# A change to a kernel

A Trainium2 kernel in raw Bass for eight cores. Each change is traced through the code before it is run; then its result is given, and at the end why.

## The inputs

From the reference program:

~~~python
kernel_name = 'mk_adaln_d1_jaxref_1024_bcaef6'
def setup_inputs(seed: int = 0):
    np.random.seed(seed)
    _w = jnp.asarray
    def _L0_attn_setup():
        import jax, jax.numpy as jnp
        import numpy as np
        B, S, H = (8, 1024, 1024)
        HEADS = 8
        HD = H // HEADS
        LAMBDA_INIT = 0.8
        LN_EPS = 1e-05
        key = jax.random.key(seed)
        ks = jax.random.split(key, 16)
        xavier = float(np.sqrt(6.0 / (H + H)))
        inp = {'hidden_states': jax.random.normal(ks[0], (B, S, H), dtype=jnp.float32), 'Wq': jax.random.uniform(ks[1], (H, H), jnp.float32, -xavier, xavier), 'bq': jnp.zeros((H,), jnp.float32), 'Wk': jax.random.uniform(ks[2], (H, H), jnp.float32, -xavier, xavier), 'bk': jnp.zeros((H,), jnp.float32), 'Wv': jax.random.uniform(ks[3], (H, H), jnp.float32, -xavier, xavier), 'bv': jnp.zeros((H,), jnp.float32), 'Wo': jax.random.uniform(ks[4], (H, H), jnp.float32, -xavier, xavier), 'bo': jnp.zeros((H,), jnp.float32), 'lambda_q1': 0.02 * jax.random.normal(ks[5], (HD,), jnp.float32), 'lambda_k1': 0.02 * jax.random.normal(ks[6], (HD,), jnp.float32), 'lambda_q2': 0.02 * jax.random.normal(ks[7], (HD,), jnp.float32), 'lambda_k2': 0.02 * jax.random.normal(ks[8], (HD,), jnp.float32), 'ln_w': jnp.ones((H,), jnp.float32), 'ln_b': jnp.zeros((H,), jnp.float32)}
        return inp
    _L0_attn_in = _L0_attn_setup()
    def _L0_ffn_setup():
        import jax, jax.numpy as jnp
        import numpy as np
        N_EMBD = 1024
        N_STATE = 4096
        key = jax.random.key(seed)
        k_x, k_w1, k_b1, k_w2, k_b2 = jax.random.split(key, 5)
        x = jax.random.normal(k_x, (4, 2048, N_EMBD), dtype=jnp.float32)
        w1 = jax.random.normal(k_w1, (N_EMBD, N_STATE), dtype=jnp.float32) * (1.0 / np.sqrt(N_EMBD))
        b1 = jax.random.normal(k_b1, (N_STATE,), dtype=jnp.float32) * 0.02
        w2 = jax.random.normal(k_w2, (N_STATE, N_EMBD), dtype=jnp.float32) * (1.0 / np.sqrt(N_STATE))
        b2 = jax.random.normal(k_b2, (N_EMBD,), dtype=jnp.float32) * 0.02
        return {'x': x, 'w1': w1, 'b1': b1, 'w2': w2, 'b2': b2}
    _L0_ffn_in = _L0_ffn_setup()
    _L0_c = _w((lambda *s: np.random.randn(*s).astype(np.float32) * 0.05)(8, 1024))
    _L0_wmod = _w((lambda *s: np.random.randn(*s).astype(np.float32) * 0.05)(1024, 6 * 1024) * (1024 ** -0.5))
    _d = {
        "L0_attn_hidden_states": _L0_attn_in["hidden_states"],
        "L0_attn_Wq": _L0_attn_in["Wq"],
        "L0_attn_bq": _L0_attn_in["bq"],
        "L0_attn_Wk": _L0_attn_in["Wk"],
        "L0_attn_bk": _L0_attn_in["bk"],
        "L0_attn_Wv": _L0_attn_in["Wv"],
        "L0_attn_bv": _L0_attn_in["bv"],
        "L0_attn_Wo": _L0_attn_in["Wo"],
        "L0_attn_bo": _L0_attn_in["bo"],
        "L0_attn_lambda_q1": _L0_attn_in["lambda_q1"],
        "L0_attn_lambda_k1": _L0_attn_in["lambda_k1"],
        "L0_attn_lambda_q2": _L0_attn_in["lambda_q2"],
        "L0_attn_lambda_k2": _L0_attn_in["lambda_k2"],
        "L0_attn_ln_w": _L0_attn_in["ln_w"],
        "L0_attn_ln_b": _L0_attn_in["ln_b"],
        "L0_ffn_w1": _L0_ffn_in["w1"],
        "L0_ffn_b1": _L0_ffn_in["b1"],
        "L0_ffn_w2": _L0_ffn_in["w2"],
        "L0_ffn_b2": _L0_ffn_in["b2"],
        "L0_c": _L0_c,
        "L0_wmod": _L0_wmod,
    }
    _x0 = _d["L0_attn_hidden_states"]
    _d["L0_attn_hidden_states"] = jax.random.normal(jax.random.fold_in(jax.random.key(seed), 1), (8, 4096, 1024), dtype=_x0.dtype)
    del _x0
    return _d
~~~

## The kernel

This version passes the check below. Parts that the changes do not touch are left out, as marked.

~~~python
import itertools
import numpy as np
from contextlib import ExitStack
import concourse.bass as bass
import concourse.mybir as mybir
from concourse.bass_utils import run_bass_kernel_spmd
F32 = mybir.dt.float32
BF16 = mybir.dt.bfloat16
AF = mybir.ActivationFunctionType
ALU = mybir.AluOpType
AXX = mybir.AxisListType.X
B, S, H, HEADS, HD, FF = 8, 4096, 1024, 8, 128, 4096
NT = S // 128
KT = H // 128
MT = FF // 128
CW = 512
NC = S // CW
QCW = 1024
NQC = S // QCW
NSEG = HEADS * NQC
NG = NSEG * NT
EPS = 1e-5
ISQ = float(1.0 / np.sqrt(HD))
LAMBDA_INIT = 0.8
OUT_SCALE = 1.0 - LAMBDA_INIT
NEG_HALF_LN_HD = float(-0.5 * np.log(HD))
R0 = 16512
RV = R0 + 65536
RW = RV + 33024
SL = [RW + 32768, RW + 49152, RW + 65536]
EX = SL[2] + 16384
AO = EX + 6144
SQ = AO + 4096
STG = SQ + 2048
CN = STG + 16384
C_C, C_BQ, C_BK, C_LNW, C_LNB, C_B1, C_L = 0, 8, 16, 24, 32, 40, 72
ORDER = [(h, qc) for h in range(6) for qc in range(NQC)]
ORDER += [(h, qc) for qc in range(NQC) for h in (6, 7)]
AVJ = [(0, 0), (0, 129), (0, 258), (1, 0), (1, 129), (1, 258), (2, 0), (2, 129)]
TB = (2, 3, 0, 1)
LAG = 4
class Waits:
    def __init__(self, engine):
        self.engine = engine
        self.passed = {}
    def wait_ge(self, sem, value):
        if self.passed.get(sem.name, 0) < value:
            self.engine.wait_ge(sem, value)
            self.passed[sem.name] = value
def use(atoms, after, before=()):
    return list(before), list(atoms), list(after)
def proj_use(h, c, w, after):
    return use([[("proj", h, c, w, kt)] for kt in range(KT)], [("proj_out", h, c, w)] + after)
def proj_uses(h, between):
    for c in range(NC):
        yield proj_use(h, c, 0, [] if c else [("square", h, c, 0)])
        if c:
            yield use([[("norm", h, c - 1)]], [("norm_out", h, c - 1), ("square", h, c, 0)])
        yield proj_use(h, c, 1, [("square", h, c, 1)])
        yield from between.get(c, ())
    yield use([[("norm", h, NC - 1)]], [("norm_out", h, NC - 1), ("bound_a", h)])
def bound_uses(h):
    yield use([[("bound_b", h)]], [], [])
def mod2_use(j):
    load = [("mod2_load", j + 1)] if j < 7 else []
    if j < 4:
        atoms = [[("mod2", j, i, k4 + k) for k in range(4)] for i in range(4) for k4 in (0, 4)]
        return use(atoms, load + [("mod2_out", j)])
    return use([[("mod2", j, 0, kt)] for kt in range(KT)], load + [("mod2_out", j)])
def head_uses(h):
    between = {1: [mod2_use(2 * h)], 5: [mod2_use(2 * h + 1)]} if h < 4 else {}
    if h >= 1:
        between[0] = bound_uses(h + 1)
    yield from proj_uses(h + 2, between)
def fold_uses():
    for ch in range(2):
        for i in range(2):
            yield use([[("wo_fold", ch, i, kt)] for kt in range(KT)],
                      [("wo_fold_out", ch, i, n) for n in range(KT if i else 1)])
def tile_uses(t):
    def more(n, *steps):
        return list(steps) if t + n < NT else []
    def back(n, *steps):
        return list(steps) if t >= n else []
# ... lines 85 to 92 left out
FOLD_IT = 24 * NT + 14
TILE_IT = 26 * NT + 13
AT = {0: [("mod2_load", 0)], 24 * NT: [("wo_load",)],
# ... lines 96 to 104 left out
    def __init__(self, steps):
        self.steps, self.todo = steps, []
        self.atoms = self.after = None
        self.pause, self.credit, self.end = 0, 0.0, 0
    def give(self, uses, end):
        self.todo += uses
        self.end = end
    def left(self):
        return sum(len(a) for _, a, _ in self.todo) + len(self.atoms or ())
    def begin(self):
        before, self.atoms, self.after = self.todo.pop(0)
        self.atoms = list(self.atoms)
        self.steps.extend(before)
    def atom(self):
        self.steps.extend(self.atoms.pop(0))
        if not self.atoms:
            self.steps.extend(self.after)
            self.atoms = None
            self.pause = 2
# ... lines 124 to 133 left out
        for _ in range(n):
# ... lines 135 to 142 left out
    def rest(self):
        while self.todo or self.atoms:
            if self.atoms is None:
                self.begin()
            self.atom()
        self.pause = 0
def stages():
    steps = []
    fill = Filler(steps)
    tiles = list(range(NT))
    for g in range(NG + 2):
        pos = g % NT
        steps.extend(AT.get(g, ()))
        if g < 24 * NT and g % (NQC * NT) == 0:
            fill.give(head_uses(g // (NQC * NT)), 2 * (g + NQC * NT) - 8)
        elif g == 24 * NT:
            fill.give(bound_uses(7), 2 * FOLD_IT)
        elif g == FOLD_IT:
            fill.give(fold_uses(), 2 * TILE_IT - 8)
        elif g >= TILE_IT and (g - TILE_IT) % 8 == 0 and g < NG - 8:
            fill.give(tile_uses(tiles.pop(0)), 2 * g + 16)
        border = pos < 4 and g >= 4
        if g < NG:
            steps.append(("qk", g))
            fill.half(2 * g, border and pos >= 1, 2 if border and pos == 2 else 0)
        if g == NG:
            steps.append(("avp", g - 2))
        elif g < NG and pos in (1, 3) and g > 1:
            steps.append(("avp", g - 3))
        elif g < NG and pos >= 4:
            steps.append(("av", g - 2))
        if g < NG:
            fill.half(2 * g + 1, border and pos in (1, 2), 1 if border and pos in (0, 2) else 0)
    fill.rest()
    steps.append(("att_end",))
    steps += [("aoT_load", NT - 8), ("aoR_load", NT - 8), ("w2_load", 0), ("w2_load", 1)]
    mt = 0
    for t in tiles:
        if t == NT - 8:
            steps += [("up", 0, n) for n in range(mt, mt + 4)]
            mt += 4
        for _, atoms, after in tile_uses(t):
            for a in atoms:
                steps.extend(a)
            steps.extend(after)
            n_up = 1 if t >= NT - 8 else 2
            steps += [("up", 0, n) for n in range(mt, mt + n_up)]
            mt += n_up
    steps += [("w2_load", 2), ("norm2", NT - 1), ("h2_store", NT - 1), ("w2_load", 3)]
    steps += [("up", 0, n) for n in range(mt, MT)]
    return steps
USE_OF = {"proj": 4, "norm": 3, "bound_b": 2, "mod2": 2, "wo_fold": 3, "wo": 3}
# ... lines 195 to 206 left out
        bank = next(cycle)
# ... lines 208 to 212 left out
def build_nc():
    nc = bass.Bass("TRN2", target_bir_lowering=False)
    def din(name, shape):
        return nc.dram_tensor(name, shape, F32, kind="ExternalInput").ap()
# ... lines 217 to 225 left out
    out_d = nc.dram_tensor("out", [S, H], F32, kind="ExternalOutput").ap()
    ao_scr = nc.dram_tensor("ao_scr", [S, H], BF16, kind="Internal").ap()
    x1_scr = nc.dram_tensor("x1_scr", [S, H], F32, kind="Internal").ap()
    g_scr = nc.dram_tensor("g_scr", [2, H], F32, kind="Internal").ap()
    h2_scr = nc.dram_tensor("h2_scr", [S, H], BF16, kind="Internal").ap()
    w1b = nc.dram_tensor("w1b", [H, FF], BF16, kind="Internal").ap()
    w2b = nc.dram_tensor("w2b", [FF, H], BF16, kind="Internal").ap()
    root = ExitStack()
    def at(name, n, dt, off, parts=128):
        return nc.alloc_sbuf_tensor_at(name, [parts, n], dt, offset=off)
# ... lines 236 to 242 left out
    Wo_sb = at("Wo_sb", KT * H, BF16, RW)
    g_sb = [at("g%d" % i, CW, BF16, RV + 1024 * i) for i in range(MT)]
    wm1 = at("wm1", KT * 2048, BF16, SL[0])
# ... lines 246 to 263 left out
    tg = [at("tg%d" % i, 512, F32, STG + 10240 + 2048 * i) for i in range(2)]
    ln_r = [at("ln_r%d" % i, KT * 128, BF16, STG + 8192 + 2048 * i) for i in range(2)]
    ga_b = at("ga_b", H, F32, STG)
    gabo = at("gabo", H, F32, STG + 4096)
    xo = [at("xo%d" % i, H, F32, RW + 16384 + 4096 * i) for i in range(3)]
    wf = [at("wf%d" % i, 512, F32, RW + 28672 + 2048 * i) for i in range(2)]
    aoR = [at("aoR%d" % i, H, BF16, SL[2] + 2048 * i) for i in range(2)]
    aoT = [at("aoT%d" % i, H, BF16, o) for i, o in enumerate((SL[2] + 4096, SL[2] + 6144, SQ))]
    h2 = [at("h2_%d" % i, H, BF16, STG + 8192 + 2048 * i) for i in range(3)]
    h2F = [at("h2F%d" % i, KT * CW, BF16, o) for i, o in enumerate((SL[2] + 8192, EX))]
    x1f = [at("x1f%d" % i, H, F32, o) for i, o in enumerate(
        (SL[2], SL[2] + 4096, STG + 8192, STG + 12288))]
    gb_b = at("gb_b", H, F32, STG)
# ... lines 277 to 279 left out
    def const(name, n, dt):
        size = -(-n * (2 if dt == BF16 else 4) // 32) * 32
        t = at(name, n, dt, cn_off[0])
        cn_off[0] += size
        return t
# ... lines 285 to 287 left out
    vecT = const("vecT", 76, F32)
    silu_T = const("silu_T", KT, BF16)
    saT, caT = const("saT", KT, F32), const("caT", KT, F32)
# ... lines 291 to 309 left out
    sc = [root.enter_context(nc.psum_tensor("sc%d" % i, [128, 1024], F32)) for i in range(2)]
    bk = [root.enter_context(nc.psum_tensor("bk%d" % i, [128, 512], F32)) for i in range(4)]
    def bank(i):
        if i < 4:
            return sc[i // 2][:, (i % 2) * 512:(i % 2 + 1) * 512]
        return bk[i - 4][:, :]
    def bank_bf(i):
        return bank(i).bitcast(BF16)
    def sem(name):
        return root.enter_context(nc.semaphore(name))
    d_vec, d_bv, d_wa, d_wb, d_wo, d_ga, d_bo = (
        sem("d_" + n) for n in ("vec", "bv", "wa", "wb", "wo", "ga", "bo"))
    d_wm = [sem("d_wm%d" % i) for i in range(4)]
    d_x = [sem("d_x%d" % i) for i in range(8)]
    d_wv = [sem("d_wv%d" % i) for i in range(4)]
# ... lines 325 to 340 left out
    p_start, v_start, a_start = sem("p_start"), sem("v_start"), sem("a_start")
    v_bn, v_mv, a_ln, a_rs, g_nm = (sem(n) for n in ("v_bn", "v_mv", "a_ln", "a_rs", "g_nm"))
    v_h, a_h = sem("v_h"), sem("a_h")
    p_T, v_hT, a_hT = sem("p_T"), sem("v_hT"), sem("a_hT")
# ... lines 345 to 348 left out
        sem(n) for n in ("p_sc", "a_exp", "p_av01", "p_av", "v_rec", "v_av"))
    p_use, v_use, a_use = sem("p_use"), sem("v_use"), sem("a_use")
    v_sq, v_silu, v_tg, v_gate, v_lnr, v_gab, v_ga = (
        sem(n) for n in ("v_sq", "v_silu", "v_tg", "v_gate", "v_lnr", "v_gab", "v_ga"))
    v_aos, v_mB, g_rB = sem("v_aos"), sem("v_mB"), sem("g_rB")
    v_x1s, v_mC, g_rC, g_rt = sem("v_x1s"), sem("v_mC"), sem("g_rC"), sem("g_rt")
    g_xg, v_h2 = sem("g_xg"), sem("v_h2")
    v_wf, v_wo = sem("v_wf"), sem("v_wo")
    v_hm, g_gbb, g_xb, p_u, a_u, p_y, v_y, v_f = (
        sem(n) for n in ("v_hm", "g_gbb", "g_xb", "p_u", "a_u", "p_y", "v_y", "v_f"))
    steps = stages()
    uses, n_by = bank_uses(steps)
    use_sem = {"D": v_use, "A": a_use}
    def done_pe(key):
        return uses[key][0] + 1
    def emptied(key):
        return use_sem[uses[key][2]], uses[key][3]
    last_proj = ("proj", 7, NC - 1, 1)
    def wait_x1(e, t):
        e.wait_ge(*emptied(("wo", t, 1)))
    def wait_hT(e, c):
        e.wait_ge(v_hT, c + 1)
        e.wait_ge(a_hT, 3 * c + 3)
    def wait_h(e, t):
        c, i = t // 4, t % 4
        if i < 2:
            e.wait_ge(v_h, 2 * c + i + 1)
        else:
            e.wait_ge(a_h, 2 * c + i - 1)
    def wait_kq(e, h, what, c):
        if h < 2:
            e.wait_ge(a_qk1, 4 * c + 2 * h + what + 1)
        else:
            s, n = emptied(("proj", h, c, what))
            e.wait_ge(s, n)
    def wait_use(e, key):
        e.wait_ge(p_use, done_pe(key))
    def wait_bank(e, key):
        before = uses[key][4]
        b = uses[key][1]
        if before is not None:
            s, n = emptied(before)
            e.wait_ge(s, n)
        elif b == 7:
            e.wait_ge(v_start, 4)
            e.wait_ge(v_nm1, 2 * NC)
            e.wait_ge(a_b4, 2)
        else:
            e.wait_ge(a_exp, NG)
    wvv = wv_st[:, :].rearrange("p (k n) -> p k n", k=KT)
    Wvd = Wv_d[:, :].rearrange("(k p) n -> p k n", p=128)
    wm1v = wm1[:, :].rearrange("p (k n) -> p k n", k=KT)
    Wkqd = [d[:, :].rearrange("(k p) n -> p k n", p=128) for d in (Wk_d, Wq_d)]
    def seg_of(g):
        return ORDER[g // NT]
    def av_out(m, b):
        n = 3 if b < 2 else 2
        return n, bk[b][:, 0:129 * n].rearrange("p (j c) -> p j c", c=129)
    def tensor_program(tensor):
        pe = Waits(tensor)
        def mm(out, lhsT, rhs, start, stop):
            return tensor.matmul(out, lhsT, rhs, start=start, stop=stop, skip_group_check=True)
        pe.wait_ge(d_vec, 160)
        pe.wait_ge(s_ident, 1)
        mm(bank(7)[:, 0:76], rows[:, :], ident_f[0:76, 0:76], True, True).then_inc(p_start, 1)
        pe.wait_ge(v_start, 2)
        pe.wait_ge(s_const, 2)
        mm(bank(7)[:, 80:82], p2m7[:, :], lam4[:, 0:2], True, True).then_inc(p_start, 1)
        pe.wait_ge(a_start, 1)
        for j in range(16):
            pe.wait_ge(d_wm[j // 4], 16)
            for kt in range(KT):
                i = mm(bank(6)[:, j:j + 1], wm1[:, kt * 2048 + j * 128:kt * 2048 + (j + 1) * 128],
                       silu_T[:, kt:kt + 1], kt == 0, kt == KT - 1)
        i.then_inc(p_start, 1)
        def transposes(c):
            pe.wait_ge(v_h, 2 * c + 2)
            pe.wait_ge(a_h, 2 * c + 2)
            for kp in range(4):
                b = TB[kp]
                if c and kp == 0:
                    pe.wait_ge(v_hT, c)
                elif c:
                    pe.wait_ge(a_hT, 3 * (c - 1) + kp)
                if b in (2, 3) and c > LAG + 1:
                    pe.wait_ge(v_v, 4 * (c - LAG - 1))
                for k2 in range(2):
                    kt = 2 * kp + k2
                    for i in range(4):
                        ins = tensor.transpose(
                            bank_bf(b)[:, k2 * 512 + i * 128:k2 * 512 + (i + 1) * 128],
                            h_bf[i][:, kt * 128:(kt + 1) * 128], ident_b[:, :])
                ins.then_inc(p_T, 1)
        def norms(c):
            for h in range(2):
                for w in range(2):
                    n = 4 * c + 2 * h + w
                    pe.wait_ge(g_sq1, n + 1)
                    if c:
                        pe.wait_ge(v_nm1, 2 * (c - 1) + h + 1)
                    else:
                        pe.wait_ge(v_start, 6)
                    mm(bank(6 + h)[64 * w:64 * w + 64, :], ones64[:, :], sqA[2 * h + w][:, :],
                       True, True).then_inc(p_nm1, 1)
        def qk_first(c, h):
            for w in range(2):
                n = 4 * c + 2 * h + w
                b = 4 + w
                if n >= 2:
                    pe.wait_ge(a_qk1, n - 1)
                pe.wait_ge(d_wa, 32)
                wait_hT(pe, c)
                for kt in range(KT):
                    i = mm(bank(b), W01[w][:, kt * 256 + h * 128:kt * 256 + (h + 1) * 128],
                           hT[:, kt * S + c * CW:kt * S + (c + 1) * CW], kt == 0, kt == KT - 1)
                i.then_inc(p_qk1, 1)
        def v_proj(c):
            pe.wait_ge(v_wvc, KT)
            for i in range(4):
                t = 4 * c + i
                b = 2 + i % 2
                ct = min(c + LAG + 1, NC - 1)
                if b == 2:
                    pe.wait_ge(v_hT, ct + 1)
                else:
                    pe.wait_ge(a_hT, 3 * ct + 1)
                if t >= 2:
                    pe.wait_ge(v_v, t - 1)
                for kt in range(KT):
                    ins = mm(bank(b), hT[:, kt * S + t * 128:kt * S + (t + 1) * 128],
                             Wvc[:, kt * CW:(kt + 1) * CW], kt == 0, kt == KT - 1)
                ins.then_inc(p_v, 1)
        transposes(0)
        for c in range(NC):
            if c >= 1:
                norms(c - 1)
            qk_first(c, 0)
            qk_first(c, 1)
            if c + 1 < NC:
                transposes(c + 1)
            if c >= LAG:
                v_proj(c - LAG)
        norms(NC - 1)
        v_proj(NC - LAG)
        v_proj(NC - LAG + 1)
        for h in range(2):
            pe.wait_ge(a_b2, h + 1)
            pe.wait_ge(v_nm1, 2 * NC)
            mm(bank(6 + h)[:, 0:1], p2m7[:, :], bnd[h][:, 2:3], True, True).then_inc(p_b3, 1)
        for c in range(NC - LAG + 2, NC):
            v_proj(c)
        def av_bank(g, b):
            h, qc = seg_of(g)
            kt = g % NT
            for j in range(3 * b, min(3 * b + 3, 8)):
                off = AVJ[j][1]
                i = mm(bk[b][:, off:off + 129], expT[g % 4][:, j * 128:(j + 1) * 128],
                       v_aug[:, kt * 516 + (h % 4) * 129:kt * 516 + (h % 4 + 1) * 129],
                       kt == 0 and off == 0, kt == NT - 1)
            if b == 2:
                i.then_inc(p_av, 1)
            elif kt == NT - 1:
                i.then_inc(p_av01, 1)
# ... lines 512 to 541 left out
        for step in steps:
# ... lines 543 to 651 left out
    def scalar_program(scalar):
        sa = Waits(scalar)
        def act(out, in_, fn, bias=0.0, scale=1.0):
            return scalar.activation(out, in_, fn, bias=bias, scale=scale)
# ... lines 656 to 658 left out
        sa.wait_ge(p_start, 2)
        act(lam4[:, 2:4], bank(7)[:, 80:82], AF.Exp, scale=128.0).then_inc(a_start, 1)
        def rstd(c):
            mvv = mvA[c % 2][:, :].rearrange("p (i s) -> p i s", s=2)
            sa.wait_ge(v_mv, 4 * c + 4)
            sa.wait_ge(s_const, 2)
            act(rsA[c % 2][:, :], mvv[:, :, 1], AF.Ln, bias=eps_c[:, 0:1]).then_inc(a_ln, 1)
            sa.wait_ge(a_ln, c + 1)
            act(rsA[c % 2][:, :], rsA[c % 2][:, :], AF.Exp, scale=-0.5).then_inc(a_rs, 1)
        def norm(c):
            sa.wait_ge(g_nm, 2 * c + 2)
            if c:
                sa.wait_ge(p_T, 4 * c)
            for i in (2, 3):
                act(h_bf[i][:, :], xr[(4 * c + i) % 8][:, :], AF.Identity,
                    bias=nmA[c % 2][:, i:i + 1], scale=rsA[c % 2][:, i:i + 1]).then_inc(a_h, 1)
        def hT_out(c):
            for kp in range(1, 4):
                b = TB[kp]
                sa.wait_ge(p_T, 4 * c + kp + 1)
                sa.wait_ge(v_start, 6)
                for k2 in range(2):
                    kt = 2 * kp + k2
                    i = act(hT[:, kt * S + c * CW:kt * S + (c + 1) * CW],
                            bank_bf(b)[:, k2 * 512:(k2 + 1) * 512], AF.Identity,
                            bias=saT[:, kt:kt + 1], scale=caT[:, kt:kt + 1])
                i.then_inc(a_hT, 1)
        def qk_out(c, h):
            for w, (dst, col) in enumerate(((kS[h], C_BK), (qS[h], C_BQ))):
                sa.wait_ge(p_qk1, 4 * c + 2 * h + w + 1)
                act(dst[:, c * CW:(c + 1) * CW], bank(4 + w), AF.Identity,
                    bias=vecT[:, col + h:col + h + 1]).then_inc(a_qk1, 1)
        rstd(0)
        norm(0)
        hT_out(0)
        rstd(1)
        for c in range(NC):
            qk_out(c, 0)
            if c + 1 < NC:
                norm(c + 1)
            qk_out(c, 1)
            if c + 1 < NC:
                hT_out(c + 1)
            if c + 2 < NC:
                rstd(c + 2)
        def bound_ln(h):
            sa.wait_ge(v_b1, h + 1)
            act(bnd[h % 2][:, 2:3], bnd[h % 2][:, 1:2], AF.Ln).then_inc(a_b2, 1)
        for h in range(2):
            bound_ln(h)
        for h in range(2):
            sa.wait_ge(p_b3, h + 1)
            act(bnd[h][:, 3:4], bank(6 + h)[:, 0:1], AF.Exp, bias=nhl_c[:, 0:1]).then_inc(a_b4, 1)
        def gelu(b, mt):
            n = MT * b + mt
            sa.wait_ge(p_u, n + 1)
            act(g_sb[mt][:, :], bank(n % 3), AF.Gelu,
                bias=vecT[:, C_B1 + mt:C_B1 + mt + 1]).then_inc(a_u, 1)
        for step in steps:
            kind = step[0]
# ... lines 719 to 739 left out
    def vector_program(vector):
        ve = Waits(vector)
        def tt(out, a, b, op):
            return vector.tensor_tensor(out, a, b, op)
        def ts(out, a, s1, s2, op0, op1=None):
            if op1 is None:
                return vector.tensor_scalar(out, a, s1, None, op0)
            return vector.tensor_scalar(out, a, s1, s2, op0, op1)
        def stt(out, a, s, b, op0, op1):
            return vector.scalar_tensor_tensor(out, a, s, b, op0, op1)
# ... lines 750 to 765 left out
        def stats(c, tiles):
            for i in tiles:
                t = 4 * c + i
                x = xr[t % 8]
                ve.wait_ge(d_x[t % 8], 16 * (t // 8 + 1))
                vector.bn_stats(bst[:, 12 * i:12 * i + 6], x[:, 0:512])
                vector.bn_stats(bst[:, 12 * i + 6:12 * i + 12], x[:, 512:1024]).then_inc(v_bn, 1)
                ve.wait_ge(v_bn, t + 1)
                vector.bn_aggr(mvA[c % 2][:, 2 * i:2 * i + 2],
                               bst[:, 12 * i:12 * i + 12]).then_inc(v_mv, 1)
        def norm(c):
            ve.wait_ge(a_rs, c + 1)
            if c:
                ve.wait_ge(p_T, 4 * c)
            for i in range(2):
                ts(h_bf[i][:, :], xr[(4 * c + i) % 8][:, :], mvA[c % 2][:, 2 * i:2 * i + 1],
                   rsA[c % 2][:, i:i + 1], ALU.subtract, ALU.mult).then_inc(v_h, 1)
        def hT_out(c):
            ve.wait_ge(p_T, 4 * c + 1)
            ve.wait_ge(v_start, 6)
            for kt in range(2):
                i = ts(hT[:, kt * S + c * CW:kt * S + (c + 1) * CW],
                       bank_bf(2)[:, kt * 512:(kt + 1) * 512], caT[:, kt:kt + 1],
                       saT[:, kt:kt + 1], ALU.mult, ALU.add)
            i.then_inc(v_hT, 1)
        def norms_out(c):
            for h in range(2):
                ve.wait_ge(p_nm1, 4 * c + 2 * h + 2)
                vector.reduce_max(nmx[h][:, c:c + 1], bank(6 + h), axis=AXX).then_inc(v_nm1, 1)
        def wv_combine(q):
            ve.wait_ge(d_wv[q], 16)
            ve.wait_ge(v_start, 4)
            for kt in (2 * q, 2 * q + 1):
                stt(Wvc[:, kt * CW:(kt + 1) * CW], wvv[:, kt, CW:H], lamneg[:, 0:1],
                    wvv[:, kt, 0:CW], ALU.mult, ALU.add).then_inc(v_wvc, 1)
        def v_out(c):
            ve.wait_ge(v_start, 5)
            for i in range(4):
                t = 4 * c + i
                ve.wait_ge(p_v, t + 1)
                tt(v_aug[:, t * 516:(t + 1) * 516].rearrange("p (j c) -> p j c", j=4)[:, :, 0:128],
                   bank(2 + i % 2).rearrange("p (j c) -> p j c", j=4),
                   bveff[:, :].rearrange("p (j c) -> p j c", j=4), ALU.add).then_inc(v_v, 1)
        def bound_max(h):
            r = h % 2
            vector.reduce_max(bnd[r][:, 0:1], nmx[r][:, :], axis=AXX).then_inc(v_b0, 1)
            ve.wait_ge(v_b0, h + 1)
            ts(bnd[r][:, 1:2], bnd[r][:, 0:1], 1e-30, None, ALU.max).then_inc(v_b1, 1)
        stats(0, range(4))
        norm(0)
        ve.wait_ge(p_start, 3)
        vector.tensor_copy(saT[:, :], bank(6)[:, 0:8])
        ts(caT[:, :], bank(6)[:, 8:16], 1.0, None, ALU.add).then_inc(v_start, 1)
        hT_out(0)
        stats(1, range(4))
        for c in range(NC):
            if c >= 1:
                norms_out(c - 1)
            if c + 1 < NC:
                norm(c + 1)
            if 1 <= c <= 4:
                wv_combine(c - 1)
            if c + 2 < NC:
                stats(c + 2, range(2))
            if c + 1 < NC:
                hT_out(c + 1)
            if c >= LAG:
                v_out(c - LAG)
            if c + 2 < NC:
                stats(c + 2, range(2, 4))
        norms_out(NC - 1)
        v_out(NC - LAG)
        ve.wait_ge(v_nm1, 2 * NC)
        for h in range(2):
            bound_max(h)
        v_out(NC - LAG + 1)
        for h in range(2):
            ve.wait_ge(a_b4, h + 1)
            ts(Bneg[:, h:h + 1], bnd[h][:, 3:4], -1.0, None, ALU.mult).then_inc(v_b5, 1)
        for c in range(NC - LAG + 2, NC):
            v_out(c)
        def row_stats(o, src, mv, s_bn, s_mv, n):
            vector.bn_stats(bst[:, o:o + 6], src[:, 0:512])
            vector.bn_stats(bst[:, o + 6:o + 12], src[:, 512:1024]).then_inc(s_bn, 1)
            ve.wait_ge(s_bn, n)
            vector.bn_aggr(mv[:, :], bst[:, o:o + 12]).then_inc(s_mv, 1)
        def modulate(b):
            ve.wait_ge(d_hf[b % 2], 16 * (b // 2 + 1))
            for kt in range(KT):
                v = h2F[b % 2][:, kt * CW:(kt + 1) * CW]
                i = ts(v, v, cbT[:, kt:kt + 1], sbT[:, kt:kt + 1], ALU.mult, ALU.add)
            i.then_inc(v_hm, 1)
        n_gab = 0
        for step in steps:
# ... lines 860 to 931 left out
            elif kind == "wo_load":
# ... lines 933 to 935 left out
                for i, (col, f) in enumerate(((C_LNB, OUT_SCALE), (C_LNW, 2.0 ** -10))):
                    ts(ln_r[i][:, :].rearrange("p (k n) -> p k n", k=KT),
                       vecT[:, col:col + 8].unsqueeze(2).to_broadcast([128, KT, 128]), f, None,
                       ALU.mult).then_inc(v_lnr, 1)
            elif kind == "wo_fold_out":
                _, ch, i, kt = step
# ... lines 942 to 944 left out
                if i == 0:
                    ve.wait_ge(d_bo, 16)
                    ve.wait_ge(d_ga, 16)
                    tt(gabo[:, cs], bank(7), gabo[:, cs], ALU.add).then_inc(v_use, 1)
                    ve.wait_ge(*emptied(key))
                    n_gab += 1
                    tt(gabo[:, cs], gabo[:, cs], ga_b[:, cs], ALU.mult).then_inc(v_gab, 1)
                    ve.wait_ge(v_gab, n_gab)
                    ts(ga_b[:, cs], ga_b[:, cs], OUT_SCALE, None, ALU.mult).then_inc(v_ga, 1)
                else:
                    w = Wo_sb[:, kt * H + ch * 512:kt * H + (ch + 1) * 512]
                    ins = stt(wf[kt % 2][:, :], w, vecT[:, C_LNW + kt:C_LNW + kt + 1], bank(7),
                              ALU.mult, ALU.subtract)
                    if kt < KT - 1:
                        ins.then_inc(v_wf, 1)
                        ve.wait_ge(v_wf, (KT - 1) * ch + kt + 1)
                    else:
                        ins.then_inc(v_use, 1)
                        ve.wait_ge(*emptied(key))
                    ve.wait_ge(v_ga, ch + 1)
                    tt(w, wf[kt % 2][:, :], ga_b[:, cs], ALU.mult).then_inc(v_wo, 1)
            elif kind == "ao_stats":
                t = step[1]
                ve.wait_ge(d_ar[t % 2], 16 * (t // 2 + 1))
                row_stats(24 * (t % 2), aoR[t % 2], mvB[t % 4], v_aos, v_mB, t + 1)
            elif kind == "x1_stats":
                t = step[1]
                wait_x1(ve, t)
                row_stats(24 * (t % 2) + 12, xo[t % 3], mvC[t % 4], v_x1s, v_mC, t + 1)
            elif kind == "wo_out":
# ... lines 975 to 980 left out
                stt(xo[t % 3][:, cs], bank(uses[key][1]), rsB[t % 4][:, 0:1], xo[t % 3][:, cs],
                    ALU.mult, ALU.add).then_inc(v_use, 1)
            elif kind == "norm2":
                t = step[1]
# ... lines 985 to 1004 left out
    def gpsimd_program(gpsimd):
        po = Waits(gpsimd)
# ... lines 1007 to 1021 left out
        def rstd(c):
            mvv = mvA[c % 2][:, :].rearrange("p (i s) -> p i s", s=2)
            po.wait_ge(a_rs, c + 1)
            gpsimd.tensor_tensor(nmA[c % 2][:, :], mvv[:, :, 0], rsA[c % 2][:, :],
                                 ALU.mult).then_inc(g_nm, 1)
            po.wait_ge(g_nm, 2 * c + 1)
            gpsimd.tensor_scalar(nmA[c % 2][:, :], nmA[c % 2][:, :], -1.0, None,
                                 ALU.mult).then_inc(g_nm, 1)
        def squares(c, h):
            for w, dst in enumerate((kS[h], qS[h])):
                n = 4 * c + 2 * h + w
                src = dst[:, c * CW:(c + 1) * CW]
                po.wait_ge(a_qk1, n + 1)
                if c:
                    po.wait_ge(p_nm1, n - 3)
                gpsimd.tensor_tensor(sqA[2 * h + w][:, :], src, src, ALU.mult).then_inc(g_sq1, 1)
# ... lines 1038 to 1053 left out
        for step in steps:
# ... lines 1055 to 1065 left out
            elif kind == "wo_load":
                wait_use(po, last_proj)
                gpsimd.dma_start(Wo_sb[:, :].rearrange("p (k n) -> p k n", k=KT),
                                 Wo_d[:, :].rearrange("(k p) n -> p k n", p=128)).then_inc(d_wo, 16)
            elif kind == "cast":
                n = step[1]
                rows_of = slice(128 * (n % 8), 128 * (n % 8 + 1))
                if n < 8:
                    gpsimd.dma_start(w1b[rows_of, :], w1_d[rows_of, :]).then_inc(d_c[0], 16)
                else:
                    gpsimd.dma_start(w2b[512 * (n - 8):512 * (n - 7), :].rearrange("(p k) n -> p (k n)", k=4),
                                     w2_d[512 * (n - 8):512 * (n - 7), :].rearrange("(p k) n -> p (k n)", k=4)
                                     ).then_inc(d_c[1], 16)
            elif kind == "xg":
                t = step[1]
                po.wait_ge(d_xo[t % 3], 16 * (t // 3 + 1))
                po.wait_ge(v_ga, 2)
                gpsimd.tensor_tensor(xo[t % 3][:, :], xo[t % 3][:, :], gabo[:, :],
                                     ALU.add).then_inc(g_xg, 1)
            elif kind == "ao_stats":
                t = step[1]
                po.wait_ge(v_mB, t + 1)
                gpsimd.tensor_scalar(rsB[t % 4][:, :], mvB[t % 4][:, 1:2], EPS, None,
                                     ALU.add).then_inc(g_rt, 1)
                n_rt += 1
                po.wait_ge(g_rt, n_rt)
                gpsimd.tensor_tensor(rsB[t % 4][:, :], rsB[t % 4][:, :], nh_c[:, :],
                                     ALU.pow).then_inc(g_rB, 1)
            elif kind == "x1_stats":
                t = step[1]
                po.wait_ge(v_mC, t + 1)
                gpsimd.tensor_scalar(rsC[t % 4][:, :], mvC[t % 4][:, 1:2], EPS, None,
                                     ALU.add).then_inc(g_rt, 1)
                n_rt += 1
                po.wait_ge(g_rt, n_rt)
                gpsimd.tensor_tensor(rsC[t % 4][:, :], rsC[t % 4][:, :], nh_c[:, :],
                                     ALU.pow).then_inc(g_rC, 1)
# ... lines 1103 to 1110 left out
    def sync_program(sync):
        sp = Waits(sync)
        for off, n, d in ((C_C, 8, c_d), (C_BQ, 8, bq_d), (C_BK, 8, bk_d), (C_LNW, 8, lnw_d),
                          (C_LNB, 8, lnb_d), (C_B1, 32, b1_d)):
            sync.dma_start(rows[off:off + n, :], d[:].rearrange("(k p) -> k p", p=128)).then_inc(d_vec, 16)
        for i, d in enumerate((lq1_d, lk1_d, lq2_d, lk2_d)):
            sync.dma_start(rows[C_L + i:C_L + i + 1, :], d[None, :]).then_inc(d_vec, 16)
        def x_first(c):
            for i in range(4):
                t = 4 * c + i
                if t >= 8:
                    wait_h(sp, t - 8)
                if c:
                    sp.wait_ge(d_wm[3], 16)
                sync.dma_start(xr[t % 8][:, :], x_d[t * 128:(t + 1) * 128, :]).then_inc(d_x[t % 8], 16)
        x_first(0)
        x_first(1)
        for c in range(NC):
            if c + 2 < NC:
                x_first(c + 2)
                if c < 4:
                    sync.dma_start(wvv[:, 2 * c:2 * c + 2, :],
                                   Wvd[:, 2 * c:2 * c + 2, :]).then_inc(d_wv[c], 16)
        def h2_load(b):
            for t in range(4 * b, 4 * b + 4):
                sp.wait_ge(d_h2[t % 3], 16 * (t // 3 + 1))
            if b >= 2:
                sp.wait_ge(p_u, MT * (b - 1))
            elif b == 1:
                sp.wait_ge(p_av, NG)
                for m in (NSEG - 2, NSEG - 1):
                    sp.wait_ge(d_ao[m % 2], 16 * (m // 2 + 1))
            else:
                sp.wait_ge(p_sc, 24 * NT)
            sync.dma_start_transpose(h2F[b % 2][:, :].rearrange("p (k n) -> p k n", k=KT),
                                     h2_scr[b * CW:(b + 1) * CW, :]).then_inc(d_hf[b % 2], 16)
        for step in steps:
# ... lines 1148 to 1167 left out
            elif kind in ("aoR_load", "aoT_load"):
# ... lines 1169 to 1173 left out
                if kind == "aoR_load":
                    if t >= 2:
                        sp.wait_ge(v_aos, t - 1)
                    sync.dma_start(aoR[t % 2][:, :], ao_scr[rows_of, :]).then_inc(d_ar[t % 2], 16)
                else:
                    if t >= 3:
                        wait_use(sp, ("wo", t - 3, 1))
                    else:
                        wait_use(sp, ("norm", 7, NC - 1))
                    sync.dma_start_transpose(aoT[t % 3][:, :].rearrange("p (k n) -> p k n", k=KT),
                                             ao_scr[rows_of, :]).then_inc(d_at[t % 3], 16)
            elif kind == "x_load":
                t = step[1]
                wait_use(sp, last_proj)
                if t >= 3:
                    sp.wait_ge(d_xs[t % 3], 16 * (t // 3))
                    sp.wait_ge(v_h2, t - 2)
                sync.dma_start(xo[t % 3][:, :], x_d[t * 128:(t + 1) * 128, :]).then_inc(d_xo[t % 3], 16)
            elif kind == "x1_store":
                t = step[1]
                wait_x1(sp, t)
                sync.dma_start(x1_scr[t * 128:(t + 1) * 128, :], xo[t % 3][:, :]).then_inc(d_xs[t % 3], 16)
            elif kind == "h2_store":
                t = step[1]
                sp.wait_ge(v_h2, t + 1)
                sync.dma_start(h2_scr[t * 128:(t + 1) * 128, :], h2[t % 3][:, :]).then_inc(d_h2[t % 3], 16)
            elif kind == "h2_load":
                h2_load(step[1])
            elif kind == "w1_load":
                n = step[1]
                cs = slice(n * 512, (n + 1) * 512)
                wait_use(sp, last_proj)
                sp.wait_ge(d_c[0], 128)
                sync.dma_start(w1_sb[:, :].rearrange("p (k f) -> p k f", k=KT)[:, :, cs],
# ... lines 1208 to 1230 left out
        def x1_load(t):
            if t >= 4:
                sp.wait_ge(d_so[t % 4], 16 * (t // 4))
            sync.dma_start(x1f[t % 4][:, :], x1_scr[t * 128:(t + 1) * 128, :]).then_inc(d_xf[t % 4], 16)
# ... lines 1235 to 1257 left out
_NC_CACHE = None
def kernel(**inputs):
    global _NC_CACHE
    if _NC_CACHE is None:
        _NC_CACHE = build_nc()
# ... lines 1263 to 1300 left out
~~~

## The check

Each version is built for the chip and then run in the instruction-level simulator with its race detector on. The run must end, and the outputs must be finite and agree with the reference within bounds. A version can fail by a data race, a semaphore race, a deadlock, NaN or inf, wrong values, a read of memory that it has not written, or a refusal by the build. The simulator fills memory that was never written with NaN and refuses most reads of bytes that still belong to an earlier tile.

## Change 1, to the kernel above

~~~diff
--- before.py
+++ after.py
@@ -37,8 +37,7 @@
 ORDER = [(h, qc) for h in range(6) for qc in range(NQC)]
 ORDER += [(h, qc) for qc in range(NQC) for h in (6, 7)]
 AVJ = [(0, 0), (0, 129), (0, 258), (1, 0), (1, 129), (1, 258), (2, 0), (2, 129)]
-TB = (2, 3, 0, 1)
-LAG = 4
+LAG = 3
 class Waits:
     def __init__(self, engine):
         self.engine = engine
@@ -267,6 +266,7 @@
     gabo = at("gabo", H, F32, STG + 4096)
     xo = [at("xo%d" % i, H, F32, RW + 16384 + 4096 * i) for i in range(3)]
     wf = [at("wf%d" % i, 512, F32, RW + 28672 + 2048 * i) for i in range(2)]
+    mg = at("mg", 512, F32, RW + 16384)
     aoR = [at("aoR%d" % i, H, BF16, SL[2] + 2048 * i) for i in range(2)]
     aoT = [at("aoT%d" % i, H, BF16, o) for i, o in enumerate((SL[2] + 4096, SL[2] + 6144, SQ))]
     h2 = [at("h2_%d" % i, H, BF16, STG + 8192 + 2048 * i) for i in range(3)]
@@ -353,7 +353,7 @@
     v_aos, v_mB, g_rB = sem("v_aos"), sem("v_mB"), sem("g_rB")
     v_x1s, v_mC, g_rC, g_rt = sem("v_x1s"), sem("v_mC"), sem("g_rC"), sem("g_rt")
     g_xg, v_h2 = sem("g_xg"), sem("v_h2")
-    v_wf, v_wo = sem("v_wf"), sem("v_wo")
+    g_wf, v_wo = sem("g_wf"), sem("v_wo")
     v_hm, g_gbb, g_xb, p_u, a_u, p_y, v_y, v_f = (
         sem(n) for n in ("v_hm", "g_gbb", "g_xb", "p_u", "a_u", "p_y", "v_y", "v_f"))
     steps = stages()
@@ -366,9 +366,11 @@
     last_proj = ("proj", 7, NC - 1, 1)
     def wait_x1(e, t):
         e.wait_ge(*emptied(("wo", t, 1)))
-    def wait_hT(e, c):
-        e.wait_ge(v_hT, c + 1)
-        e.wait_ge(a_hT, 3 * c + 3)
+    def wait_hT(e, c, kt):
+        if kt < 2:
+            e.wait_ge(v_hT, c + 1)
+        else:
+            e.wait_ge(a_hT, 3 * c + kt // 2)
     def wait_h(e, t):
         c, i = t // 4, t % 4
         if i < 2:
@@ -414,18 +416,11 @@
         pe.wait_ge(v_start, 2)
         pe.wait_ge(s_const, 2)
         mm(bank(7)[:, 80:82], p2m7[:, :], lam4[:, 0:2], True, True).then_inc(p_start, 1)
-        pe.wait_ge(a_start, 1)
-        for j in range(16):
-            pe.wait_ge(d_wm[j // 4], 16)
-            for kt in range(KT):
-                i = mm(bank(6)[:, j:j + 1], wm1[:, kt * 2048 + j * 128:kt * 2048 + (j + 1) * 128],
-                       silu_T[:, kt:kt + 1], kt == 0, kt == KT - 1)
-        i.then_inc(p_start, 1)
         def transposes(c):
             pe.wait_ge(v_h, 2 * c + 2)
             pe.wait_ge(a_h, 2 * c + 2)
             for kp in range(4):
-                b = TB[kp]
+                b = kp
                 if c and kp == 0:
                     pe.wait_ge(v_hT, c)
                 elif c:
@@ -457,8 +452,8 @@
                 if n >= 2:
                     pe.wait_ge(a_qk1, n - 1)
                 pe.wait_ge(d_wa, 32)
-                wait_hT(pe, c)
                 for kt in range(KT):
+                    wait_hT(pe, c, kt)
                     i = mm(bank(b), W01[w][:, kt * 256 + h * 128:kt * 256 + (h + 1) * 128],
                            hT[:, kt * S + c * CW:kt * S + (c + 1) * CW], kt == 0, kt == KT - 1)
                 i.then_inc(p_qk1, 1)
@@ -468,34 +463,37 @@
                 t = 4 * c + i
                 b = 2 + i % 2
                 ct = min(c + LAG + 1, NC - 1)
-                if b == 2:
-                    pe.wait_ge(v_hT, ct + 1)
-                else:
-                    pe.wait_ge(a_hT, 3 * ct + 1)
+                pe.wait_ge(a_hT, 3 * ct + b)
                 if t >= 2:
                     pe.wait_ge(v_v, t - 1)
                 for kt in range(KT):
                     ins = mm(bank(b), hT[:, kt * S + t * 128:kt * S + (t + 1) * 128],
                              Wvc[:, kt * CW:(kt + 1) * CW], kt == 0, kt == KT - 1)
                 ins.then_inc(p_v, 1)
+        pe.wait_ge(a_start, 1)
         transposes(0)
+        for j in range(16):
+            pe.wait_ge(d_wm[j // 4], 16)
+            for kt in range(KT):
+                i = mm(bank(6)[:, j:j + 1], wm1[:, kt * 2048 + j * 128:kt * 2048 + (j + 1) * 128],
+                       silu_T[:, kt:kt + 1], kt == 0, kt == KT - 1)
+        i.then_inc(p_start, 1)
         for c in range(NC):
+            qk_first(c, 0)
             if c >= 1:
                 norms(c - 1)
-            qk_first(c, 0)
-            qk_first(c, 1)
             if c + 1 < NC:
                 transposes(c + 1)
+            qk_first(c, 1)
             if c >= LAG:
                 v_proj(c - LAG)
         norms(NC - 1)
         v_proj(NC - LAG)
-        v_proj(NC - LAG + 1)
         for h in range(2):
             pe.wait_ge(a_b2, h + 1)
             pe.wait_ge(v_nm1, 2 * NC)
             mm(bank(6 + h)[:, 0:1], p2m7[:, :], bnd[h][:, 2:3], True, True).then_inc(p_b3, 1)
-        for c in range(NC - LAG + 2, NC):
+        for c in range(NC - LAG + 1, NC):
             v_proj(c)
         def av_bank(g, b):
             h, qc = seg_of(g)
@@ -674,7 +672,7 @@
                     bias=nmA[c % 2][:, i:i + 1], scale=rsA[c % 2][:, i:i + 1]).then_inc(a_h, 1)
         def hT_out(c):
             for kp in range(1, 4):
-                b = TB[kp]
+                b = kp
                 sa.wait_ge(p_T, 4 * c + kp + 1)
                 sa.wait_ge(v_start, 6)
                 for k2 in range(2):
@@ -692,15 +690,15 @@
         norm(0)
         hT_out(0)
         rstd(1)
+        norm(1)
         for c in range(NC):
             qk_out(c, 0)
             if c + 1 < NC:
-                norm(c + 1)
+                hT_out(c + 1)
             qk_out(c, 1)
-            if c + 1 < NC:
-                hT_out(c + 1)
             if c + 2 < NC:
                 rstd(c + 2)
+                norm(c + 2)
         def bound_ln(h):
             sa.wait_ge(v_b1, h + 1)
             act(bnd[h % 2][:, 2:3], bnd[h % 2][:, 1:2], AF.Ln).then_inc(a_b2, 1)
@@ -785,7 +783,7 @@
             ve.wait_ge(v_start, 6)
             for kt in range(2):
                 i = ts(hT[:, kt * S + c * CW:kt * S + (c + 1) * CW],
-                       bank_bf(2)[:, kt * 512:(kt + 1) * 512], caT[:, kt:kt + 1],
+                       bank_bf(0)[:, kt * 512:(kt + 1) * 512], caT[:, kt:kt + 1],
                        saT[:, kt:kt + 1], ALU.mult, ALU.add)
             i.then_inc(v_hT, 1)
         def norms_out(c):
@@ -798,9 +796,9 @@
             for kt in (2 * q, 2 * q + 1):
                 stt(Wvc[:, kt * CW:(kt + 1) * CW], wvv[:, kt, CW:H], lamneg[:, 0:1],
                     wvv[:, kt, 0:CW], ALU.mult, ALU.add).then_inc(v_wvc, 1)
-        def v_out(c):
+        def v_out(c, tiles=range(4)):
             ve.wait_ge(v_start, 5)
-            for i in range(4):
+            for i in tiles:
                 t = 4 * c + i
                 ve.wait_ge(p_v, t + 1)
                 tt(v_aug[:, t * 516:(t + 1) * 516].rearrange("p (j c) -> p j c", j=4)[:, :, 0:128],
@@ -818,31 +816,37 @@
         ts(caT[:, :], bank(6)[:, 8:16], 1.0, None, ALU.add).then_inc(v_start, 1)
         hT_out(0)
         stats(1, range(4))
+        norm(1)
         for c in range(NC):
             if c >= 1:
                 norms_out(c - 1)
-            if c + 1 < NC:
-                norm(c + 1)
-            if 1 <= c <= 4:
-                wv_combine(c - 1)
             if c + 2 < NC:
                 stats(c + 2, range(2))
             if c + 1 < NC:
                 hT_out(c + 1)
-            if c >= LAG:
-                v_out(c - LAG)
             if c + 2 < NC:
                 stats(c + 2, range(2, 4))
+            if c == LAG:
+                wv_combine(2)
+                wv_combine(3)
+            if c >= LAG:
+                v_out(c - LAG, range(2))
+            if c + 2 < NC:
+                norm(c + 2)
+            if c >= LAG:
+                v_out(c - LAG, range(2, 4))
+            if c == LAG - 1:
+                wv_combine(0)
+                wv_combine(1)
         norms_out(NC - 1)
-        v_out(NC - LAG)
         ve.wait_ge(v_nm1, 2 * NC)
         for h in range(2):
             bound_max(h)
-        v_out(NC - LAG + 1)
+        v_out(NC - LAG)
         for h in range(2):
             ve.wait_ge(a_b4, h + 1)
             ts(Bneg[:, h:h + 1], bnd[h][:, 3:4], -1.0, None, ALU.mult).then_inc(v_b5, 1)
-        for c in range(NC - LAG + 2, NC):
+        for c in range(NC - LAG + 1, NC):
             v_out(c)
         def row_stats(o, src, mv, s_bn, s_mv, n):
             vector.bn_stats(bst[:, o:o + 6], src[:, 0:512])
@@ -953,16 +957,13 @@
                     ts(ga_b[:, cs], ga_b[:, cs], OUT_SCALE, None, ALU.mult).then_inc(v_ga, 1)
                 else:
                     w = Wo_sb[:, kt * H + ch * 512:kt * H + (ch + 1) * 512]
-                    ins = stt(wf[kt % 2][:, :], w, vecT[:, C_LNW + kt:C_LNW + kt + 1], bank(7),
-                              ALU.mult, ALU.subtract)
-                    if kt < KT - 1:
-                        ins.then_inc(v_wf, 1)
-                        ve.wait_ge(v_wf, (KT - 1) * ch + kt + 1)
-                    else:
-                        ins.then_inc(v_use, 1)
+                    if kt == 0:
+                        ve.wait_ge(v_ga, ch + 1)
+                        tt(mg[:, :], bank(7), ga_b[:, cs], ALU.mult).then_inc(v_use, 1)
                         ve.wait_ge(*emptied(key))
-                    ve.wait_ge(v_ga, ch + 1)
-                    tt(w, wf[kt % 2][:, :], ga_b[:, cs], ALU.mult).then_inc(v_wo, 1)
+                    ve.wait_ge(g_wf, KT * ch + kt + 1)
+                    stt(w, wf[kt % 2][:, :], vecT[:, C_LNW + kt:C_LNW + kt + 1], mg[:, :],
+                        ALU.mult, ALU.subtract).then_inc(v_wo, 1)
             elif kind == "ao_stats":
                 t = step[1]
                 ve.wait_ge(d_ar[t % 2], 16 * (t // 2 + 1))
@@ -1082,6 +1083,16 @@
                 po.wait_ge(v_ga, 2)
                 gpsimd.tensor_tensor(xo[t % 3][:, :], xo[t % 3][:, :], gabo[:, :],
                                      ALU.add).then_inc(g_xg, 1)
+            elif kind == "wo_fold_out" and step[2] == 1:
+                _, ch, _, kt = step
+                n = KT * ch + kt
+                po.wait_ge(d_wo, 16)
+                po.wait_ge(v_ga, ch + 1)
+                wait_use(po, last_proj)
+                if n >= 2:
+                    po.wait_ge(v_wo, n - 1)
+                gpsimd.tensor_tensor(wf[kt % 2][:, :], Wo_sb[:, kt * H + ch * 512:kt * H + (ch + 1) * 512],
+                                     ga_b[:, ch * 512:(ch + 1) * 512], ALU.mult).then_inc(g_wf, 1)
             elif kind == "ao_stats":
                 t = step[1]
                 po.wait_ge(v_mB, t + 1)
@@ -1125,12 +1136,12 @@
                 sync.dma_start(xr[t % 8][:, :], x_d[t * 128:(t + 1) * 128, :]).then_inc(d_x[t % 8], 16)
         x_first(0)
         x_first(1)
-        for c in range(NC):
-            if c + 2 < NC:
-                x_first(c + 2)
-                if c < 4:
-                    sync.dma_start(wvv[:, 2 * c:2 * c + 2, :],
-                                   Wvd[:, 2 * c:2 * c + 2, :]).then_inc(d_wv[c], 16)
+        for c in range(2, NC):
+            x_first(c)
+            if c in (4, 5):
+                for q in (2 * c - 8, 2 * c - 7):
+                    sync.dma_start(wvv[:, 2 * q:2 * q + 2, :],
+                                   Wvd[:, 2 * q:2 * q + 2, :]).then_inc(d_wv[q], 16)
         def h2_load(b):
             for t in range(4 * b, 4 * b + 4):
                 sp.wait_ge(d_h2[t % 3], 16 * (t // 3 + 1))
~~~

### Trace

1. The hunks in order.
   - `TB` goes and `LAG` becomes 3.
   - `mg` is added: 512 F32 at `RW + 16384`.
   - `v_wf` becomes `g_wf`.
   - `wait_hT` becomes per kt.
   - PE: `transposes(0)` moves ahead of the bank-6 modulation matmuls, transposes use banks 0..3 in order, and `qk_first`, `norms`, `transposes` and `v_proj` are reordered.
   - ScalarE: `norm` runs one chunk earlier and `hT_out` moves between the two `qk_out` calls.
   - VectorE: chunk-0 hT comes from bank 0, and `wv_combine`, `norm` and `v_out` are reordered.
   - The Wo fold is split: GpSimd makes `w*ga` in `wf`, VectorE makes `mg` and combines them.
   - SP: the wv loads move to after x chunks 4 and 5.

2. Start-up: can the moved `transposes(0)` block? It needs `v_h` 2 and `a_h` 2. VectorE runs `stats(0)` and `norm(0)` before `ve.wait_ge(p_start, 3)`, and ScalarE runs `rstd(0)` and `norm(0)` before `hT_out(0)`. Neither needs `p_start` 3, so PE reaches the bank-6 matmuls. `pe.wait_ge(a_start, 1)` still precedes them.

3. Bank mapping. kp=0 goes to bank 0, read by `bank_bf(0)`. kp 1..3 go to banks 1..3, read by ScalarE with `b = kp`. Reuse waits are `v_hT >= c` for kp 0 and `a_hT >= 3(c-1)+kp` for the rest, matching the new readers. In `qk_first`, kt 0,1 wait `v_hT c+1`; kt 2..7 wait `3c+1`, `3c+2`, `3c+3`. These match the producers.

4. Banks 2 and 3 are shared with `v_proj`. `transposes(5)`, in trip 4, waits `v_v >= 4*(5-3-1) = 4`; only `v_proj(0)` (trip 3) came before it. `transposes(7)` waits 12, with chunks 0..2 done before. `v_proj(0)`, with ct=4, waits `a_hT` 14 for bank 2 and 15 for bank 3, which are kp 2 and kp 3 of chunk 4. The last, c=5..7, clamp ct to 7. Each reader is covered.

5. A middle trip, c=3, tested for a cycle.
   - PE: `qk_first(3,0)`, `norms(2)`, `transposes(4)` (needs `norm(4)`, which both engines issue in trip 2), `qk_first(3,1)`, `v_proj(0)` (needs `v_wvc` 8).
   - VectorE: `norms_out(2)`, stats 5, `hT_out(4)`, `wv_combine(2)`, `wv_combine(3)`, two v tiles, `norm(5)` (`a_rs` 6, `p_T` 20), two more tiles.
   - ScalarE: `qk_out(3,0)`, `hT_out(4)`, `qk_out(3,1)`, `rstd(5)`, `norm(5)`.
   - No printed wait points forward. The order of GpSimd's `rstd` and `squares` calls is left out, so its place in the chain cannot be confirmed.

6. Loads of wv: quarters 0 and 1 follow `x_first(4)`, whose `wait_h` covers tiles 8..11, i.e. `norm(2)`, issued in trip 0. Quarters 2 and 3 follow `x_first(5)`, i.e. `norm(3)`, trip 1. The combines run in trips 2 and 3, so each load can be reached.

7. Small buffers. Does `stats(c+2)` overwrite `mvA[c%2]` while GpSimd's `rstd(c)` reads it? Earlier VectorE passed `hT_out(c)`, which waited on `transposes(c)`, which waited `a_h 2c+2`, which waited `g_nm 2c+2`. Closed. `rsA` is rewritten only after `v_mv 4(c+2)+4`, and those stats come after `norm(c)` on VectorE. `h_bf` is guarded by `p_T 4c`.

8. Tail. PE does `norms(7)`, `v_proj(5)`, the bound matmuls, then `v_proj(6)` and `v_proj(7)`. VectorE does `norms_out(7)`, `bound_max`, `v_out(5)`, `Bneg`, then 6 and 7. `v_proj(5)` needs `v_v` up to 22, which `v_out(5)` gives without `p_b3`. No loop. Bank 0's last reader is now VectorE, and `qk_first(7,0)` already waited `v_hT 8`.

9. Fold handshake. GpSimd n waits `v_ga ch+1`, and `v_wo n-1` for n>=2, which is the read of the same `wf` slot by n-2. VectorE waits `g_wf n+1`. At kt=0 it writes `mg` from bank 7, increments `v_use`, and waits on it. The value `(w*ga)*lnw - m*ga` equals the old `(w*lnw - m)*ga`. Operands are SBUF for GpSimd and one PSUM input for VectorE, both legal.

10. Who else owns `mg`'s bytes? `mg` covers RW+16384 to RW+18432. `xo[0]` covers RW+16384 to RW+20480, so `mg` lies inside `xo[0]`. The existing `wf` starts at RW+28672, exactly past `xo[2]`. Another writer is `x_load(0)`: `wait_use(sp, last_proj)`, then, because t<3, no further wait, then the DMA into `xo[0]`. The printed branch has no wait on `v_wo`, `v_use` or `v_ga`. The later `xg` wait `v_ga, 2` is GpSimd's, after the load.

11. Could SP's earlier steps supply the order? `x_load(0)` has to precede tile 0's output projection, and tiles start at TILE_IT = 26*NT+13. The fold is given an end of `2 * TILE_IT - 8` half-steps, i.e. up to about g = 26*NT+9. All eight `wo_fold_out(1,1,n)` steps come only after that last use's final atom. Printed SP waits that could come earlier include `last_proj`, the `norm` use, `d_c`; none covers `v_wo`. A store of attention output for segment 25 would follow VectorE work due near 26*NT+1, which can come before the last fold steps. The AT table, Filler pacing and SP's store branch are left out, so an ordering there is not excluded, but none is printed.

12. Consequence: the DMA can put x rows into the bytes VectorE writes and re-reads for ch=1. DMA and VectorE are ordered only by a semaphore; the Trainium skill's page "DMA: Bandwidth & Descriptors" gives the completion semaphore as the ordering available, and "Trainium Architecture — The Big Picture" says engines meet only through semaphores. If the DMA lands during the fold, Wo is also wrong, but the unordered access comes first.

13. Weighing: the prologue reordering traces clean on the printed lines, apart from GpSimd's hidden order. The exposed place is `mg` under `xo[0]`, with `x_load(0)` gated only by `last_proj`. The forecast is a data race between that DMA and VectorE's accesses to `mg`. The remaining doubt is hidden step placement.

Verdict before the run: it fails with a data race (chance of passing: 30 in 100).

### Result

The version failed with a data race.

~~~text
RaceCondition: Single-core race (core 0)
WRITE(xo0_133) without proper synchronization with prior op WRITE(mg_138) which is DVE instruction #656, but this WRITE is only synchronized with DVE instructions through #655. The current op is SDMA packets on HWDGE queue of SP (qSPDynamicHW) engines 0,1,2,3,4,5,6,7,8,9,10,11,12,13,14,15 (#86 on engine 0).
Prior Instruction I-25400 : DVE TensorTensor out=[dt.float32@mg_138_set:[[512, 128], [1, 512]]] in=[dt.float32@bk3_set:[[512, 128], [1, 512]], dt.float32@ga_b_131_set+512:[[1024, 128], [1, 512]]] op=AluOpType.mult  update:S[v_use]++1
Current Instruction I-353 :  SP DMACopy out=[dt.float32@xo0_133_set:[[1024, 128], [1, 1024]]] in=[dt.float32@x_set:[[1024, 128], [1, 1024]]] queue=qSPDynamicHW mode=Copy oob_is_err=True cce_op=AluOpType.bypass single_packet=False ant_dge_precooked=True  update:S[d_xo0]+=16
~~~

## Trying a fix

Steps 10 to 12 hold: the prior VectorE #656 is ch=1's `mg` write; the current SP DMA is `x_load(0)` into `xo0`, covered only through #655. `mg` needs bytes outside `xo`; `tg[1]`'s slot is next written by VectorE's own `h2[2]`, whereas a new SP wait could form a cycle.

~~~diff
--- before.py
+++ after.py
@@ -267,5 +267,5 @@
     xo = [at("xo%d" % i, H, F32, RW + 16384 + 4096 * i) for i in range(3)]
     wf = [at("wf%d" % i, 512, F32, RW + 28672 + 2048 * i) for i in range(2)]
-    mg = at("mg", 512, F32, RW + 16384)
+    mg = at("mg", 512, F32, STG + 12288)
     aoR = [at("aoR%d" % i, H, BF16, SL[2] + 2048 * i) for i in range(2)]
     aoT = [at("aoT%d" % i, H, BF16, o) for i, o in enumerate((SL[2] + 4096, SL[2] + 6144, SQ))]
~~~

The 2048 bytes end at STG+14336, clear of `ga_b`, `gabo`, both `ln_r` and every `xo`. The printed sharers are `tg[1]`, likely finished with the modulation uses, `h2[2]`, which VectorE should write after its fold, and the much later `x1f[3]`. No wait is added, so no new cycle arises. The risk is a left-out buffer in STG, or GpSimd's new fold branch placed badly among the hidden steps; a pass is more likely. Chance of passing: 77 in 100.

The patched version passed the check.

The run confirms that `mg` at STG+12288 leaves no fault the check can see; the patched version was not run on a chip. The patch cures the fault: the x load no longer writes those bytes, and no wait is added, so nothing of the change is given up. That STG is free there during the fold was a guess at left-out lines. A `v_wo` wait before `x_load(0)` was feared to form a cycle; that is untested.

## Why change 1 failed

The rule is that a DMA and VectorE on the same bytes are ordered only by a semaphore wait, and `wait_use(sp, last_proj)` covers the older owner of those bytes, not the fold. It comes from the code and the message; the skill's architecture page adds that engines meet only through semaphores.

In the passing kernel no fold scratch lay under `xo`: `wf` starts at RW+28672, where `xo[2]` ends.

On a chip nothing holds the DMA back either: landing mid-fold it would corrupt `mg` and then Wo, and a later `mg` write would spoil x. Harm is possible (not run).

The trace in hindsight. The forecast was right, by the right cause. Steps 10 and 11 decided it.

One detail of step 1 is false: VectorE takes kt 0 and 1 of every chunk's hT from bank 0, not the hT of chunk 0 alone; step 3 has the mapping right and the forecast does not rest on it. Step 4 leaves out that `ct` is clamped to 7 for c=4 too. Recounted: `mg` ended at RW+18432, and at its new place it ends at STG+14336.

Steps 5 and 11 rested on left-out lines: GpSimd's `rstd`/`squares` order, and the AT table, pacing and SP store branch. The result settles step 11's doubt: SP's waits did not reach the `mg` write. The patched version, with the prologue as the change left it, passes, so step 5's doubt closes for the simulator.

To carry over. When scratch is placed by hand at a fixed offset, compute which other tensors own those bytes. Check that the next write to them, by a DMA or by an engine, is ordered after the scratch's last use and not only after an older owner's, and that the scratch's first write is ordered after the last use by the owner before it. Between a DMA and an engine that did not issue it, that order takes a semaphore wait, direct or through a chain of waits.
